# A change to a kernel

A Trainium2 kernel in raw Bass. Each change is traced through the code before it is run; then its result is given, and at the end why.

## The inputs

From the reference program:

~~~python
kernel_name = 'mk_perceiver_d1_seqx_r4_df94c9'
~~~

The reference program's inputs, by name, type and shape:

~~~text
x: float32 [1, 128, 256]
ctx_1024: float32 [1, 12544, 256]
L0_xattn_ln_l_w: float32 [256]
L0_xattn_ln_l_b: float32 [256]
L0_xattn_ln_c_w: float32 [256]
L0_xattn_ln_c_b: float32 [256]
L0_xattn_Wq: float32 [256, 1024]
L0_xattn_Wkv: float32 [256, 2048]
L0_xattn_Wo: float32 [1024, 256]
L0_xattn_bo: float32 [256]
L0_attn_Wq: float32 [256, 256]
L0_attn_bq: float32 [256]
L0_attn_Aq: float32 [8, 256]
L0_attn_Bq: float32 [256, 8]
L0_attn_Wk: float32 [256, 256]
L0_attn_bk: float32 [256]
L0_attn_Ak: float32 [8, 256]
L0_attn_Bk: float32 [256, 8]
L0_attn_Wv: float32 [256, 256]
L0_attn_bv: float32 [256]
L0_attn_Av: float32 [8, 256]
L0_attn_Bv: float32 [256, 8]
L0_attn_Wo: float32 [256, 256]
L0_attn_bo: float32 [256]
L0_attn_Ao: float32 [8, 256]
L0_attn_Bo: float32 [256, 8]
L0_ffn_weight: float8_e4m3fn [256, 256]
L0_ffn_weight_scale: float32 []
L0_ffn_bias: float32 [256]
~~~

## The kernel

This version passes the check below. Parts that the changes do not touch are left out, as marked.

~~~python
from contextlib import ExitStack
import numpy as np
import concourse.bass as bass
from concourse import mybir
ALU = mybir.AluOpType
ACT = mybir.ActivationFunctionType
AX_X = mybir.AxisListType.X
F32 = mybir.dt.float32
F32R = mybir.dt.float32r
BF16 = mybir.dt.bfloat16
U8 = mybir.dt.uint8
U16 = mybir.dt.uint16
I32 = mybir.dt.int32
FP16 = mybir.dt.float16
P = 128
EPS = 1e-5
FP8_MAX = 448.0
LORA_SCALE = 2.0
def perceiver_layer(
    nc, x, ctx, ctxT, cols, crows, Wq, WkT, Wv, Wo, bo,
    aWq, aAq, aBq, aWk, aAk, aBk, aWv, abv, aAv, aBv, aWo, abo, aAo, aBo,
    f_weight, f_scale, f_bias, out,
):
    _, N, D = x.shape
    S = ctx.shape[1]
    INNER = Wq.shape[1]
    H = 16
    DH = INNER // H
    KD = D // P
    MI = INNER // P
    TILES = S // P
    PAIRS = TILES // 2
    PASSES = 2
    HP = H // PASSES
    CH = 2
    CW = HP * P // CH
    HC = HP // CH
    ALL = PASSES * TILES
    SCALE = DH ** -0.5
    MH = MI // PASSES
    SLOTS = 4
    LAST = D - 1
    EXP_LO, EXP_HI = (float(np.float32(np.exp(np.float64(s)))) for s in (-11.0, 11.0))
    AH = 16
    AD = D // AH
    R = aAq.shape[0]
    HT = P // AD
    VW = DH + 1
    HB = 512 // VW
    assert N == P and S == TILES * P and TILES == 2 * PAIRS and D == 2 * P
    with ExitStack() as stack:
        def sb(name, shape, dt=F32):
            return stack.enter_context(nc.sbuf_tensor(name, shape, dt))
        def sem(name):
            return stack.enter_context(nc.semaphore(name))
        bank = [stack.enter_context(nc.psum_tensor(f"bank{n}", [P, 512], F32)) for n in range(8)]
        acc = [[bank[k * CH + c] for c in range(CH)] for k in range(KD)]
        sc_bank = bank[4:6]
        tr_bank = bank[6:8]
        align_pad = sb("align_pad", [P, 32])
        ident = sb("ident", [P, P])
        x_sb = sb("x_sb", [P, D])
        crow_all = sb("crow_all", [P, 2, D])
        w_row, b_row = crow_all[:, 0, :], crow_all[:, 1, :]
        lat = sb("lat", [P, D])
        latT = sb("latT", [P, KD, P])
        wq = sb("wq", [P, KD, INNER])
        wkT = sb("wkT", [P, MI, D])
        wkE = sb("wkE", [P, MI, D])
        fold_junk = sb("fold_junk", [P, D])
        fold_y = sb("fold_y", [P, MH, D])
        qT = sb("qT", [P, MI, P])
        qk_hi = sb("qk_hi", [P, KD, H * P], F32R)
        qk_lo = sb("qk_lo", [P, KD, H * P], F32R)
        x_pair = [sb(f"x_pair{s}", [P, 2, D]) for s in range(SLOTS)]
# ... lines 76 to 94 left out
        ones_row = sb("ones_row", [1, P])
# ... lines 96 to 128 left out
        wvE = sb("wvE", [P, KD, H, VW])
        def flat_of(t):
            return t[:, :, :].rearrange("p m d -> p (m d)")
        att = flat_of(wkE)[:, 0:INNER].rearrange("p (h d) -> p h d", h=H)
        attT = flat_of(wkE)[:, INNER:2 * INNER].rearrange("p (m q) -> p m q", m=MI)
        akT = flat_of(wkT).rearrange("p (k h t) -> p k h t", k=KD, h=HT)
        a_p = flat_of(wq).rearrange("p (h t) -> p h t", h=AH)
        t_flat = t_all[:, :, :, :].rearrange("p s k q -> p (s k q)")
        a_pT = t_flat[:, 0:AH * P].rearrange("p (h t) -> p h t", h=AH)
        t_rest = t_flat[:, AH * P:AH * P + 2 * KD * D].bitcast(U16).rearrange("p (n k d) -> p n k d", n=4, k=KD)
# ... lines 139 to 141 left out
        fn, fv, f_pow, f_magic = diff[0][:, 0, :], diff[0][:, 1, :], diff[1][:, 0, :], diff[1][:, 1, :]
        f_sum, y = lat, fold_junk
        hT, aqT, aoT = latT, qT[:, 0:KD, :], qT[:, KD:2 * KD, :]
        ao = sb("ao", [P, AH, AD])
        s_x = sem("x_loaded")
        s_cols = sem("cols_loaded")
        s_crows = sem("ctx_rows_loaded")
        s_wq = [sem(f"wq_half{n}_loaded") for n in range(PASSES)]
        s_wkT = [sem(f"wkT_half{n}_loaded") for n in range(PASSES)]
        s_late = sem("late_weights_loaded")
        s_const = sem("pool_constants_ready")
# ... lines 153 to 156 left out
        s_latn = sem("lat_normalised")
        s_latTp = sem("lat_transposed")
        s_latT = sem("latT_ready")
        s_fold = sem("wk_weighted")
        s_wkE = sem("wk_folded")
        s_qTp = sem("qT_computed")
        s_qT = sem("qT_ready")
        s_qkp = sem("qk_computed")
        s_qkhi = sem("qk_hi_ready")
        s_qklo = sem("qk_lo_ready")
        s_xin = [sem(f"ctx_pair{s}_loaded") for s in range(SLOTS)]
        s_tin = [sem(f"ctxT_pair{s}_loaded") for s in range(SLOTS)]
# ... lines 169 to 171 left out
        s_crstd = sem("ctx_rstd_sigma_mean_stored")
# ... lines 173 to 233 left out
        LATE = 16 * (3 + 4 * 3 + 2 + 3)
        def row(v):
            return v.rearrange("(a d) -> a d", a=1)
        def rows(w):
            return w.rearrange("(k p) n -> p k n", p=P)
        x_rows = x.rearrange("a n d -> (a n) d")
        out_rows = out.rearrange("a n d -> (a n) d")
        ctx_pairs = ctx.rearrange("a (i b s) d -> (a i) s b d", b=2, s=P)
        def head_col(h):
            m, a = h // 2, h % 2
            return (m // MH * CH + a) * CW + m % MH * P
        block = stack.enter_context(nc.Block())
        AW_BANK = (4, 5, 3, 3)
        UNROLL = 4
        LOOPED = 40
        FOLD_PAIRS = (41, 42, 43, 44)
        QK_PAIRS = (45, 46)
        WARM = 10
        def passes(eng, pair):
            for p in range(PASSES):
                pair(p, 0, 0)
                with eng.Fori(1, 1 + LOOPED, UNROLL) as i:
                    for u in range(UNROLL):
                        pair(p, i + u, 1 + u)
                for i in range(1 + LOOPED, PAIRS):
                    pair(p, i, i)
        def slot(p, phase, ahead, n):
            return (p * PAIRS + phase + ahead) % n
        def stored(p, i, ahead):
            if isinstance(i, int) and i + ahead >= PAIRS:
                p, i = p + 1, i - PAIRS
            return 4 * (i + ahead + 1) if p == 0 else 4 * PAIRS + 2 * (i + ahead + 1)
        def landed(p, i, phase, ahead, n):
            s = slot(p, phase, ahead, n)
            return (i + (p * PAIRS + ahead - s)) * (16 // n) + 16
        @block.sync
        def _(sp):
            def load(gp_slot, i):
                pick = bass.ds(i, 1)
                sp.dma_start(x_pair[gp_slot][:, :, :], ctx_pairs[pick, :, :, :].rearrange("i s b d -> (i s) b d"))\
                  .then_inc(s_xin[gp_slot], 16)
                sp.dma_start(t_pair[gp_slot], ctxT[pick, :, :, :].rearrange("i s k q -> (i s) k q"))\
                  .then_inc(s_tin[gp_slot], 16)
            def sigma_row(gp_slot, i):
                for b in range(2):
                    sp.dma_start(diff[gp_slot][0:1, 0, b * P:(b + 1) * P], sig_all[:, bass.ds(2 * i + b, 1)],
                                 allow_slow_non_contiguous=True).then_inc(s_row[gp_slot], 16)
            sp.dma_start(x_sb[:, :], x_rows).then_inc(s_x, 16)
            sp.dma_start(x_pair[0][:, :, :], ctx_pairs[0, :, :, :]).then_inc(s_xin[0], 16)
            sp.dma_start(wkT[:, 0:MH, :], WkT[:, 0:MH, :]).then_inc(s_wkT[0], 16)
            sp.dma_start(t_pair[0], ctxT[0, :, :, :]).then_inc(s_tin[0], 16)
            for n in range(1, SLOTS):
                load(n, n)
                if n == 2:
                    sp.dma_start(wkT[:, MH:MI, :], WkT[:, MH:MI, :]).then_inc(s_wkT[1], 16)
            for n in range(1, 3):
                sp.wait_ge(s_crstd, stored(0, n, 0))
                sp.wait_ge(s_diff, n + 1)
                sigma_row(n % 2, n)
            def late(dst, src):
                sp.dma_start(dst, src, allow_slow_non_contiguous=True).then_inc(s_late, 16)
            scale_all = bass.AP(f_scale.tensor, 0, [[0, P], [1, 1]])
            bias_all = bass.AP(f_bias.tensor, 0, [[0, P], [1, D]])
            late_loads = [(wv[:, :, :], rows(Wv)), (wo[:, :, :], rows(Wo)), (bo_row[:, :], row(bo))]
            for n, (w, a, b_) in enumerate(((aWq, aAq, aBq), (aWk, aAk, aBk), (aWv, aAv, aBv), (aWo, aAo, aBo))):
                late_loads += [(aw[n][:, :, :], rows(w)), (aa[n], a), (abT[n][:, :], b_.rearrange("d r -> r d"))]
            late_loads += [(abv_row[:, :], row(abv)), (abo_row[:, :], row(abo)),
                           (f_bytes[:, :, :], rows(f_weight.bitcast(U8))), (f_ws[:, :], scale_all), (f_b[:, :], bias_all)]
            assert 16 * len(late_loads) == LATE
            def pair(p, i, phase):
                gp = p * PAIRS + i
                static = isinstance(i, int)
                ended = static and p == PASSES - 1
                if not (ended and i + 4 >= PAIRS):
                    ni = i + 4 - PAIRS if static and i + 4 >= PAIRS else i + 4
                    sp.wait_ge(s_z, 2 * gp + 2)
                    load(slot(p, phase, 4, SLOTS), ni)
                if not (ended and i + 3 >= PAIRS):
                    ni = i + 3 - PAIRS if static and i + 3 >= PAIRS else i + 3
                    if p == 0 and not (static and i + 3 >= PAIRS):
                        sp.wait_ge(s_crstd, stored(p, i, 3))
                    sp.wait_ge(s_diff, gp + 4)
                    sigma_row(slot(p, phase, 3, 2), ni)
                if static and p == 0 and i > LOOPED:
                    at = (i - LOOPED - 1) * 3
                    for dst, src in late_loads[at:at + 3]:
                        late(dst, src)
            assert (PAIRS - LOOPED - 1) * 3 >= len(late_loads)
            passes(sp, pair)
            sp.wait_ge(s_out, 16)
        @block.gpsimd
        def _(pool):
            steps = [0]
            def const_step(ins):
                steps[0] += 1
                ins.then_inc(s_pstep, 1)
                pool.wait_ge(s_pstep, steps[0])
            const_step(pool.memset(ident[:, :], 0.0))
            pool.affine_select(out=ident[:, :], in_=ident[:, :], compare_op=ALU.not_equal, fill=1.0, base=0,
                               pattern=[[-1, P]], channel_multiplier=1).then_inc(s_const, 1)
            const_step(pool.memset(half_pow[:, :], 0.5))
            pool.memset(neg_half[:, :], -0.5).then_inc(s_const, 1)
            def inv_sqrt(n):
                pool.wait_ge(s_var, n)
                pool.tensor_tensor(rstd[:, :], veps[:, :], neg_half[:, 0:1], ALU.pow).then_inc(s_rstd, 1)
            def ctx_rstd(gp, s, s4, i):
                pool.wait_ge(s_cvar, gp + 1)
                pair_cols = bass.ds(2 * i, 2)
                pool.tensor_tensor(sig_all[:, pair_cols], c_veps[s][:, :], half_pow[:, :], ALU.pow).then_inc(s_crstd, 1)
                pool.tensor_tensor(c_rstd[s4][:, :], c_veps[s][:, :], neg_half[:, :], ALU.pow).then_inc(s_crstd, 1)
                pool.tensor_tensor(rstd_all[:, pair_cols], c_veps[s][:, :], neg_half[:, :], ALU.pow).then_inc(s_crstd, 1)
                pool.tensor_copy(mean_all[:, pair_cols], c_mv[s4][:, :, 0]).then_inc(s_crstd, 1)
            def ctx_again(s4, i):
                pair_cols = bass.ds(2 * i, 2)
                pool.tensor_copy(c_rstd[s4][:, :], rstd_all[:, pair_cols]).then_inc(s_crstd, 1)
                pool.tensor_copy(c_mv[s4][:, :, 0], mean_all[:, pair_cols]).then_inc(s_crstd, 1)
            def z_low(gp, s, b):
                pool.wait_ge(s_zhi, 2 * gp + b + 1)
                pool.tensor_tensor(z_lo[s][:, b, 0:LAST], z[s][:, b, 0:LAST], z_hi[s][:, b, 0:LAST].bitcast(F32),
                                   ALU.subtract).then_inc(s_zlo, 1)
            const_step(pool.memset(ones_row[:, :], 1.0))
            for s in range(2):
                const_step(pool.memset(z_hi[s][:, :, LAST:D].bitcast(F32), 1.0))
                const_step(pool.memset(z_lo[s][:, :, LAST:D].bitcast(F32), 0.0))
# ... lines 358 to 364 left out
            pool.affine_select(out=last_row[:, :], in_=last_row[:, :], compare_op=ALU.not_equal, fill=1.0,
                               base=-(P - 1), pattern=[[0, 1]], channel_multiplier=1).then_inc(s_const, 1)
            const_step(pool.memset(head_mask[:, :], 1.0))
            const_step(pool.affine_select(out=head_mask[:, :], in_=head_mask[:, :], compare_op=ALU.is_ge, fill=0.0,
                                          base=0, pattern=[[-AD, HT]], channel_multiplier=1))
            pool.affine_select(out=head_mask[:, :], in_=head_mask[:, :], compare_op=ALU.is_ge, fill=0.0,
                               base=AD - 1, pattern=[[AD, HT]], channel_multiplier=-1).then_inc(s_const, 1)
            pool.memset(av[:, :, AD:AD + 1], 1.0).then_inc(s_const, 1)
            pool.memset(foldT[:, 0, P:D], 0.0).then_inc(s_const, 1)
            def pair(p, i, phase):
                gp = p * PAIRS + i
                static = isinstance(i, int)
                over = static and i + 1 >= PAIRS
                if not (over and p == PASSES - 1):
                    z_low(gp + 1, slot(p, phase, 1, 2), 0)
                if p == 0 and not (static and i + 3 >= PAIRS):
                    ctx_rstd(gp + 3, slot(p, phase, 3, 2), slot(p, phase, 3, SLOTS), i + 3)
                elif not (static and p == PASSES - 1 and i + 3 >= PAIRS):
                    ctx_again(slot(p, phase, 3, SLOTS), i + 3 - PAIRS if static and i + 3 >= PAIRS else i + 3)
                if not (over and p == PASSES - 1):
                    z_low(gp + 1, slot(p, phase, 1, 2), 1)
# ... lines 386 to 393 left out
        def _(pe):
            def mm3(dst, hi, lo, mhi, mlo, start, stop):
                pe.matmul(dst, hi, mhi, start=start, stop=False)
                pe.matmul(dst, hi, mlo, start=False, stop=False)
                return pe.matmul(dst, lo, mhi, start=False, stop=stop)
            def scores(p, gp, s, b, c, first=False):
                g = 2 * gp + b
                if b == 0 and c == 0:
                    pe.wait_ge(s_dlo, gp + 1)
                if not first:
                    pe.wait_ge(s_exp, CH * (g - 1) + c + 1)
                cols = slice((p * CH + c) * CW, (p * CH + c + 1) * CW)
                keys = slice(b * P, (b + 1) * P)
                for k in range(KD):
                    ins = mm3(sc_bank[c][:, :], d_hi[s][:, k, keys], d_lo[s][:, k, keys], qk_hi[:, k, cols],
                              qk_lo[:, k, cols], k == 0, k == KD - 1)
                ins.then_inc(s_scores, 1)
# ... lines 411 to 419 left out
                    ins = mm3(acc[k][c][:, :], z_hi[s][:, b, ks], z_lo[s][:, b, ks], p_hi[b][c][:, :], p_lo[b][c][:, :],
                              start, stop)
                ins.then_inc(s_pv, 1)
            def q_heads(half, dst):
                pe.wait_ge(s_wq[half], 16)
                for m in range(half * MH, (half + 1) * MH):
                    for k in range(KD):
                        ins = pe.matmul(dst[:, (m % MH) * P:(m % MH + 1) * P], wq[:, k, m * P:(m + 1) * P],
                                        latT[:, k, :], start=(k == 0), stop=(k == KD - 1))
                ins.then_inc(s_qTp, 1)
            def qk_block(half, k, dsts):
                for m in range(half * MH, (half + 1) * MH):
                    for a in range(CH):
                        hd = slice(a * DH, (a + 1) * DH)
                        ins = pe.matmul(dsts[a][:, (m % MH) * P:(m % MH + 1) * P], wkE[hd, m, k * P:(k + 1) * P],
                                        qT[hd, m, :], start=True, stop=True)
                        if m % MH == MH - 1:
                            ins.then_inc(s_qkp, 1)
            def keep_warm(n):
                for _ in range(n):
                    pe.matmul(bank[5][:, 0:P], ident[:, :], ident[:, :], start=True, stop=True)
            pe.wait_ge(s_const, 1)
            keep_warm(WARM)
            pe.wait_ge(s_latn, 1)
            for k in range(KD):
                ins = pe.transpose(bank[6][:, k * P:(k + 1) * P], lat[:, k * P:(k + 1) * P], ident[:, :])
            ins.then_inc(s_latTp, 1)
            pe.wait_ge(s_latT, KD)
            q_heads(0, bank[7])
            pe.wait_ge(s_crstd, 1)
            for b in range(2):
                ins = pe.matmul(bank[4][0:1, b * P:(b + 1) * P], sig_all[:, b:b + 1], ident[:, :], start=True, stop=True)
            ins.then_inc(s_sigp, 1)
            q_heads(1, bank[6])
            pe.wait_ge(s_qT, 1)
            pe.wait_ge(s_wkE, MH)
            pe.wait_ge(s_fold, 2 * MH)
            for k in range(KD):
                qk_block(0, k, (bank[2 * k], bank[2 * k + 1]))
            pe.wait_ge(s_row0, 1)
            for c in range(CH):
                pe.wait_ge(s_qklo, KD * (c + 1))
                scores(0, 0, 0, 0, c, first=True)
            def pair(p, i, phase):
                gp = p * PAIRS + i
                static = isinstance(i, int)
                for b in range(2):
                    next_p = p + 1 if static and i == PAIRS - 1 and b == 1 else p
                    first = static and i == 0 and b == 0
                    last = static and i == PAIRS - 1 and b == 1
                    ended = last and p == PASSES - 1
                    for c in range(CH):
                        if not ended:
                            scores(next_p, gp + b, slot(p, phase, b, 2), 1 - b, c)
                        weighted_sum(gp, slot(p, phase, 0, 2), b, c, first, last, saved=p * KD if first else 0)
                if static and p == 0 and i in QK_PAIRS:
                    k = QK_PAIRS.index(i)
                    if k == 0:
                        pe.wait_ge(s_qT, 2)
                        pe.wait_ge(s_wkE, MI)
                        pe.wait_ge(s_fold, 2 * MI)
                    else:
                        pe.wait_ge(s_qklo, KD * CH + CH * k)
                    qk_block(1, k, (bank[6], bank[7]))
            passes(pe, pair)
            pe.wait_ge(s_late, LATE)
            pe.wait_ge(s_foldT, 1)
# ... lines 487 to 493 left out
            for c in range(CH):
                pe.wait_ge(s_save[c], PASSES * KD)
            for h in range(H):
                if h % (H // 2) == 0:
# ... lines 498 to 603 left out
        @block.scalar
        def _(act):
            act.dma_start(col_all[:, :], cols).then_inc(s_cols, 16)
            act.dma_start(crow_all[:, :, :], bass.AP(crows.tensor, 0, [[0, P], [D, 2], [1, D]])).then_inc(s_crows, 16)
            for n in range(PASSES):
                half = slice(n * MH * P, (n + 1) * MH * P)
                act.dma_start(wq[:, :, half], rows(Wq)[:, :, half]).then_inc(s_wq[n], 16)
            act.wait_ge(s_const, 2)
            act.activation(warm[:, :], neg_half[:, 0:1], ACT.Exp)
            def centre(m):
                act.wait_ge(s_fold, 2 * m + 1)
                act.activation(wkE[:, m, 1:D], fold_y[:, m % MH, 1:D], ACT.Identity, bias=neg_mean[:, m:m + 1],
                               scale=-float(D)).then_inc(s_wkE, 1)
            def qT_scaled(half, src):
                act.wait_ge(s_qTp, half + 1)
                act.activation(qT[:, half * MH:(half + 1) * MH, :], src[:, :].rearrange("p (m q) -> p m q", m=MH),
                               ACT.Identity, scale=SCALE).then_inc(s_qT, 1)
            def qk_high(half, k, a, src):
                act.wait_ge(s_qkp, (half * KD + k) * CH + a + 1)
                act.copy(qk_hi[:, k, (half * CH + a) * CW:(half * CH + a + 1) * CW], src[:, :]).then_inc(s_qkhi, 1)
            def d_high(n):
                act.wait_ge(s_row[1] if n else s_row0, 32 if n else 1)
                act.copy(d_hi[n][:, :, :], diff[n][:, :, :]).then_inc(s_dhi, 1)
            def exps(g, s4, b, c, first=False):
                act.wait_ge(s_scores, CH * g + c + 1)
                if not first:
                    act.wait_ge(s_plo, CH * (g - 1) + c + 1)
                act.activation(ex[c][:, :], sc_bank[c][:, :], ACT.Exp, scale=c_rstd[s4][:, b:b + 1])\
                   .then_inc(s_exp, 1)
            def p_high(g, b, c, used=True):
                act.wait_ge(s_clip, CH * g + c + 1)
                if used:
                    act.wait_ge(s_pv, CH * (g - 2) + c + 1)
                act.copy(p_hi[b][c][:, :], ex[c][:, :]).then_inc(s_phi, 1)
            def z_high(gp, s, b, used=True):
                act.wait_ge(s_z, 2 * gp + b + 1)
                if used:
                    act.wait_ge(s_pv, 2 * CH * (gp - 1))
                act.copy(z_hi[s][:, b, 0:LAST], z[s][:, b, 0:LAST]).then_inc(s_zhi, 1)
            act.wait_ge(s_cols, 16)
            act.wait_ge(s_latTp, 1)
            for k in range(KD):
                act.activation(latT[:, k, :], bank[6][:, k * P:(k + 1) * P], ACT.Identity, bias=lat_b[:, k:k + 1],
                               scale=lat_w[:, k:k + 1]).then_inc(s_latT, 1)
            centre(0)
            centre(1)
            qT_scaled(0, bank[7])
            act.wait_ge(s_sigp, 1)
            act.wait_ge(s_diff, 1)
            act.copy(diff[0][0:1, 0, :], bank[4][0:1, 0:2 * P]).then_inc(s_row0, 1)
            centre(2)
            centre(3)
            d_high(0)
            for a in range(CH):
                for k in range(KD):
                    qk_high(0, k, a, bank[2 * k + a])
            act.wait_ge(s_crstd, stored(0, 0, 0))
            for c in range(CH):
                exps(0, 0, 0, c, first=True)
                z_high(0, 0, c, used=False)
                p_high(0, 0, c, used=False)
            d_high(1)
            qT_scaled(1, bank[6])
            def pair(p, i, phase):
                gp = p * PAIRS + i
                static = isinstance(i, int)
                over = static and i == PAIRS - 1
                ended = over and p == PASSES - 1
                for b in range(2):
                    g = 2 * gp + b
                    more1 = not (ended and b == 1)
                    start = static and p == 0 and i == 0
                    if b == 1 and more1:
                        act.wait_ge(s_crstd, stored(p, i, 1))
                    for c in range(CH):
                        if c == 1 and over and b == 1:
                            act.wait_ge(s_pv, CH * g + 1)
                            for k in range(KD):
                                act.copy(sums[:, k, p * HP * P:p * HP * P + CW], acc[k][0][:, :]).then_inc(s_save[0], 1)
                        if more1:
                            exps(g + 1, slot(p, phase, b, SLOTS), 1 - b, c)
                            p_high(g + 1, 1 - b, c, used=not (start and b == 0))
                        if c != b and not ended:
                            z_high(gp + 1, slot(p, phase, 1, 2), b, used=not start)
                if static and p == 0 and i in FOLD_PAIRS:
                    centre(MH + FOLD_PAIRS.index(i))
                if static and p == 0 and i in QK_PAIRS:
                    for a in range(CH):
                        qk_high(1, QK_PAIRS.index(i), a, bank[6 + a])
            passes(act, pair)
            for n in range(4):
                half, kd = n // 2, n % 2
# ... lines 696 to 698 left out
            def effective_weights(n):
                act.wait_ge(s_awp[n], 1)
                act.copy(awE[n][:, :, :], bank[AW_BANK[n]][:, :].rearrange("p (k d) -> p k d", k=KD))\
                   .then_inc(s_awE[n], 1)
            def self_exp(n):
                act.wait_ge(s_ashift, n + 1)
                act.activation(a_p[:, 4 * n:4 * n + 4, :], a_p[:, 4 * n:4 * n + 4, :], ACT.Exp,
                               scale=AD ** -0.5).then_inc(s_aexp, 1)
            act.wait_ge(s_attTp, 1)
            act.copy(attT[:, 0:4, :], bank[4][:, :].rearrange("p (m q) -> p m q", m=4)).then_inc(s_attT0, 1)
            effective_weights(1)
            effective_weights(0)
# ... lines 711 to 737 left out
        def _(dve):
            count = [0]
            def link(ins):
                count[0] += 1
                ins.then_inc(s_dstep, 1)
                dve.wait_ge(s_dstep, count[0])
# ... lines 744 to 751 left out
            def ctx_stats(gp, i, s, b):
                dve.wait_ge(s_xin[s], i)
                dve.bn_stats(c_stats[b][:, :], x_pair[s][:, b, :]).then_inc(s_cst, 1)
            def ctx_aggr(s, b):
                dve.bn_aggr(c_mv[s][:, b, :], c_stats[b][:, :]).then_inc(s_cag, 1)
            def ctx_veps(gp, s, s4):
                dve.wait_ge(s_cag, 2 * gp + 2)
                dve.tensor_scalar(c_veps[s][:, :], c_mv[s4][:, :, 1], EPS, None, ALU.add).then_inc(s_cvar, 1)
            def tile_z(gp, s4, s, b, used=True):
                if used and b == 0:
                    dve.wait_ge(s_zlo, 2 * (gp - 1))
                dve.tensor_scalar(z[s][:, b, 0:LAST], x_pair[s4][:, b, 0:LAST], c_mv[s4][:, b, 0:1],
                                  c_rstd[s4][:, b:b + 1], ALU.subtract, ALU.mult).then_inc(s_z, 1)
            def difference(s4, s):
                dve.tensor_tensor(diff[s][:, :, :], t_pair[s4][:, 0:KD, :],
                                  t_pair[s4][:, KD, :].unsqueeze(1).to_broadcast([P, KD, 2 * P]), ALU.subtract)\
                   .then_inc(s_diff, 1)
            def d_low(gp, s):
                dve.wait_ge(s_dhi, gp + 1)
                dve.tensor_tensor(d_lo[s][:, :, :], diff[s][:, :, :], d_hi[s][:, :, :].bitcast(F32), ALU.subtract)\
                   .then_inc(s_dlo, 1)
            def clip(g, c):
                dve.wait_ge(s_exp, CH * g + c + 1)
                dve.tensor_scalar(ex[c][:, :], ex[c][:, :], EXP_LO, EXP_HI, ALU.max, ALU.min).then_inc(s_clip, 1)
            def p_low(g, b, c):
                dve.wait_ge(s_phi, CH * g + c + 1)
                dve.tensor_tensor(p_lo[b][c][:, :], ex[c][:, :], p_hi[b][c][:, :].bitcast(F32), ALU.subtract)\
                   .then_inc(s_plo, 1)
            def fold(m):
                y = fold_y[:, m % MH, :]
                dve.scalar_tensor_tensor(y, wkT[:, m, :], -1.0 / D, w_row, ALU.mult, ALU.mult,
                                         accum_out=neg_mean[:, m:m + 1]).then_inc(s_fold, 1)
                if m:
                    dve.wait_ge(s_fold, 2 * m)
                dve.scalar_tensor_tensor(fold_junk[:, :], wkT[:, m, :], 1.0, b_row, ALU.mult, ALU.mult,
                                         accum_out=wkE[:, m, 0:1]).then_inc(s_fold, 1)
            def qk_low(n, half, k, a, src):
                cols = slice((half * CH + a) * CW, (half * CH + a + 1) * CW)
                dve.wait_ge(s_qkhi, n + 1)
                dve.tensor_tensor(qk_lo[:, k, cols], src[:, :], qk_hi[:, k, cols].bitcast(F32), ALU.subtract)\
                   .then_inc(s_qklo, 1)
            def first_stats(n):
                for b in range(2):
                    ctx_stats(n, 16, n, b)
                for b in range(2):
                    dve.wait_ge(s_cst, 2 * n + b + 1)
                    ctx_aggr(n, b)
                if n == 2:
                    dve.wait_ge(s_crstd, stored(0, 0, 0))
                ctx_veps(n, n % 2, n)
            dve.wait_ge(s_x, 16)
# ... lines 803 to 806 left out
            dve.wait_ge(s_rstd, 1)
            dve.tensor_scalar(lat[:, :], x_sb[:, :], mv[:, 0:1], rstd[:, 0:1], ALU.subtract, ALU.mult)\
               .then_inc(s_latn, 1)
            first_stats(0)
            dve.wait_ge(s_wkT[0], 16)
            dve.wait_ge(s_crows, 16)
            fold(0)
            fold(1)
            dve.wait_ge(s_tin[0], 16)
            difference(0, 0)
            fold(2)
            fold(3)
            first_stats(1)
            d_low(0, 0)
            for a in range(CH):
                for k in range(KD):
                    qk_low(KD * a + k, 0, k, a, bank[2 * k + a])
            dve.wait_ge(s_crstd, stored(0, 0, 0))
            for c in range(CH):
                tile_z(0, 0, 0, c, used=False)
                if c == 1:
                    dve.wait_ge(s_tin[1], 16)
                    difference(1, 1)
                clip(0, c)
                p_low(0, 0, c)
            first_stats(2)
            d_low(1, 1)
            dve.wait_ge(s_tin[2], 16)
            dve.wait_ge(s_dlo, 1)
            difference(2, 0)
            def pair(p, i, phase):
# ... lines 838 to 885 left out
                if static and p == 0 and i in FOLD_PAIRS:
                    if i == FOLD_PAIRS[0]:
                        dve.wait_ge(s_wkT[1], 16)
                    fold(MH + FOLD_PAIRS.index(i))
                if static and p == 0 and i in QK_PAIRS:
                    for a in range(CH):
                        qk_low(KD * CH + CH * QK_PAIRS.index(i) + a, 1, QK_PAIRS.index(i), a, bank[6 + a])
                if static and p == PASSES - 1 and i == PAIRS - 3:
                    fold_weights()
            def fold_weights():
                dve.wait_ge(s_const, 6)
                dve.wait_ge(s_cols, 16)
                dve.tensor_copy(identb[:, :], ident[:, :])
                link(dve.scalar_tensor_tensor(neg_w_last[:, :], ctx_w[:, 1:2], -1.0, last_row[:, :], ALU.mult, ALU.mult))
                dve.tensor_scalar(foldT[:, 0, 0:P], ident[:, :], ctx_w[:, 0:1], None, ALU.mult)
                dve.tensor_scalar(foldT[:, 1, 0:P], ident[:, :], 0.0, neg_w_last[:, 0:1], ALU.mult, ALU.add)
                link(dve.tensor_scalar(foldT[:, 1, P:D], ident[:, :], ctx_w[:, 1:2], neg_w_last[:, 0:1], ALU.mult, ALU.add))
                for k in range(KD):
                    ins = dve.tensor_copy(foldT[:, k, D - 1:D], ctx_b[:, k:k + 1])
                ins.then_inc(s_foldT, 1)
# ... lines 906 to 920 left out
            def per_head(t, n, w):
                return t.unsqueeze(2).to_broadcast([P, n, w])
# ... lines 923 to 970 left out
            link(dve.tensor_tensor(f_sum[:, :], fv[:, :], f_magic[:, :], ALU.add))
            dve.tensor_tensor(f_q[:, :], f_sum[:, :], f_magic[:, :], ALU.subtract).then_inc(s_fq, 1)
            dve.tensor_tensor(f_row_scale[:, :], f_xs[:, :], f_ws[:, :], ALU.mult)
            link(dve.tensor_tensor(x2b[:, :], x2[:, :], f_b[:, :], ALU.add))
# ... lines 975 to 977 left out
PRE = "L0_xattn_"
_OUTS = [((1, 128, 256), 'float32')]
def kernel(**inputs):
# ... lines 981 to 983 left out
    given = {name: np.asarray(v) for name, v in inputs.items()}
    D = given["x"].shape[-1]
    ctx = given["ctx_1024"]
    S = ctx.shape[1]
    INNER = given[PRE + "Wq"].shape[1]
    keys_T = ctx.reshape(S // (2 * P), 2 * P, D // P, P).transpose(0, 3, 2, 1)
    first = np.broadcast_to(ctx.reshape(S // (2 * P), 1, 1, 2 * P, D)[..., 0], (S // (2 * P), P, 1, 2 * P))
    vectors = [given[n] for n in (PRE + "ln_l_w", PRE + "ln_l_b", PRE + "ln_c_w", PRE + "ln_c_b",
                                  "L0_attn_bq", "L0_attn_bk")]
    laid = dict(
        x=given["x"], ctx=ctx, ctxT=np.concatenate([keys_T, first], axis=2),
        cols=np.concatenate([v.reshape(D // P, P).T for v in vectors], axis=1),
        crows=np.stack([given[PRE + "ln_c_w"], given[PRE + "ln_c_b"]]),
        Wq=given[PRE + "Wq"],
        WkT=given[PRE + "Wkv"][:, 0:INNER].T.reshape(INNER // P, P, D).transpose(1, 0, 2),
        Wv=given[PRE + "Wkv"][:, INNER:2 * INNER],
        Wo=given[PRE + "Wo"], bo=given[PRE + "bo"])
# ... lines 1001 to 1006 left out
    laid.update(f_weight=given["L0_ffn_weight"], f_scale=given["L0_ffn_weight_scale"], f_bias=given["L0_ffn_bias"])
    arrays, args = {}, {}
    for name, v in laid.items():
        a = np.ascontiguousarray(v)
        arrays[f"in_{name}_dram"] = a
        args[name] = nc.dram_tensor(f"in_{name}_dram", a.shape, mybir.dt.from_np(a.dtype), kind="ExternalInput").ap()
    for i, (shape, dtype) in enumerate(_OUTS):
        dt = mybir.dt.from_np(np.dtype(dtype))
        args["out"] = nc.dram_tensor(f"out_{i}_dram", shape, dt, kind="ExternalOutput").ap()
# ... lines 1016 to 1019 left out
~~~

## The check

Each version is built for the chip and then run in the instruction-level simulator with its race detector on. The run must end, and the outputs must be finite and agree with the reference within bounds. A version can fail by a data race, a semaphore race, a deadlock, NaN or inf, wrong values, a read of memory that it has not written, or a refusal by the build. The simulator fills memory that was never written with NaN and refuses most reads of bytes that still belong to an earlier tile. The race detector takes semaphore waits and drains, with what follows from them, as order. Queue order serves between TensorE's matmuls and transposes, except in the row-tile case below; on another engine it does not order a compute instruction's write after an earlier compute instruction's read, whatever the distance. It also counts as data races, when nothing orders them, two engines on one PSUM bank and 32-partition quadrant, reads included; two matmuls from different row tiles of one tiling mode into one bank and quadrant; and two Pool instructions in which different Q7 cores both read or both write the same 16 partitions, the cores being counted from each operand's start partition. A wait on an engine's compute instruction covers its earlier compute instructions. Most reads of SBUF or PSUM bytes last written under another tensor's name are refused, padding included.

## Change 1, to the kernel above

~~~diff
--- before.py
+++ after.py
@@ -22,8 +22,8 @@
     f_weight, f_scale, f_bias, out,
 ):
     _, N, D = x.shape
-    S = ctx.shape[1]
-    INNER = Wq.shape[1]
+    PAIRS, INNER = ctx.shape[0], WkT.shape[1] * P
+    S = PAIRS * 2 * P
     H = 16
     DH = INNER // H
     KD = D // P
@@ -38,6 +38,7 @@
     ALL = PASSES * TILES
     SCALE = DH ** -0.5
     MH = MI // PASSES
+    CM = MH // CH
     SLOTS = 4
     LAST = D - 1
     EXP_LO, EXP_HI = (float(np.float32(np.exp(np.float64(s)))) for s in (-11.0, 11.0))
@@ -53,18 +54,19 @@
             return stack.enter_context(nc.sbuf_tensor(name, shape, dt))
         def sem(name):
             return stack.enter_context(nc.semaphore(name))
-        bank = [stack.enter_context(nc.psum_tensor(f"bank{n}", [P, 512], F32)) for n in range(8)]
+        wide = [stack.enter_context(nc.psum_tensor(f"wide{n}", [P, 2, 512], F32)) for n in range(4)]
+        bank = [wide[n // 2][:, n % 2, :] for n in range(8)]
         acc = [[bank[k * CH + c] for c in range(CH)] for k in range(KD)]
         sc_bank = bank[4:6]
-        tr_bank = bank[6:8]
         align_pad = sb("align_pad", [P, 32])
         ident = sb("ident", [P, P])
         x_sb = sb("x_sb", [P, D])
         crow_all = sb("crow_all", [P, 2, D])
+        crow_one = sb("crow_one", [1, 2 * D])
         w_row, b_row = crow_all[:, 0, :], crow_all[:, 1, :]
         lat = sb("lat", [P, D])
         latT = sb("latT", [P, KD, P])
-        wq = sb("wq", [P, KD, INNER])
+        wq = sb("wq", [P, PASSES, KD, MH * P])
         wkT = sb("wkT", [P, MI, D])
         wkE = sb("wkE", [P, MI, D])
         fold_junk = sb("fold_junk", [P, D])
@@ -132,7 +134,7 @@
         att = flat_of(wkE)[:, 0:INNER].rearrange("p (h d) -> p h d", h=H)
         attT = flat_of(wkE)[:, INNER:2 * INNER].rearrange("p (m q) -> p m q", m=MI)
         akT = flat_of(wkT).rearrange("p (k h t) -> p k h t", k=KD, h=HT)
-        a_p = flat_of(wq).rearrange("p (h t) -> p h t", h=AH)
+        a_p = wq[:, :, :, :].rearrange("p n k m -> p (n k m)").rearrange("p (h t) -> p h t", h=AH)
         t_flat = t_all[:, :, :, :].rearrange("p s k q -> p (s k q)")
         a_pT = t_flat[:, 0:AH * P].rearrange("p (h t) -> p h t", h=AH)
         t_rest = t_flat[:, AH * P:AH * P + 2 * KD * D].bitcast(U16).rearrange("p (n k d) -> p n k d", n=4, k=KD)
@@ -142,7 +144,7 @@
         fn, fv, f_pow, f_magic = diff[0][:, 0, :], diff[0][:, 1, :], diff[1][:, 0, :], diff[1][:, 1, :]
         f_sum, y = lat, fold_junk
         hT, aqT, aoT = latT, qT[:, 0:KD, :], qT[:, KD:2 * KD, :]
-        ao = sb("ao", [P, AH, AD])
+        ao = fold_y[:, 0, :].rearrange("p (h d) -> p h d", h=AH)
         s_x = sem("x_loaded")
         s_cols = sem("cols_loaded")
         s_crows = sem("ctx_rows_loaded")
@@ -157,6 +159,8 @@
         s_latn = sem("lat_normalised")
         s_latTp = sem("lat_transposed")
         s_latT = sem("latT_ready")
+        s_crowp = sem("ctx_rows_on_all_partitions")
+        s_crow = sem("ctx_rows_ready")
         s_fold = sem("wk_weighted")
         s_wkE = sem("wk_folded")
         s_qTp = sem("qT_computed")
@@ -238,17 +242,18 @@
             return w.rearrange("(k p) n -> p k n", p=P)
         x_rows = x.rearrange("a n d -> (a n) d")
         out_rows = out.rearrange("a n d -> (a n) d")
-        ctx_pairs = ctx.rearrange("a (i b s) d -> (a i) s b d", b=2, s=P)
         def head_col(h):
             m, a = h // 2, h % 2
-            return (m // MH * CH + a) * CW + m % MH * P
+            return (m // CM * CM + a) * CM * P + m % CM * P
         block = stack.enter_context(nc.Block())
         AW_BANK = (4, 5, 3, 3)
         UNROLL = 4
         LOOPED = 40
         FOLD_PAIRS = (41, 42, 43, 44)
         QK_PAIRS = (45, 46)
-        WARM = 10
+        Q_BANK = (bank[7], bank[5])
+        QK_WIDE = ((wide[0], wide[1]), (wide[3], wide[0]))
+        CHUNK_M = [range(c * CM, (c + 1) * CM) for c in range(CH)]
         def passes(eng, pair):
             for p in range(PASSES):
                 pair(p, 0, 0)
@@ -270,7 +275,7 @@
         def _(sp):
             def load(gp_slot, i):
                 pick = bass.ds(i, 1)
-                sp.dma_start(x_pair[gp_slot][:, :, :], ctx_pairs[pick, :, :, :].rearrange("i s b d -> (i s) b d"))\
+                sp.dma_start(x_pair[gp_slot][:, :, :], ctx[pick, :, :, :].rearrange("i s b d -> (i s) b d"))\
                   .then_inc(s_xin[gp_slot], 16)
                 sp.dma_start(t_pair[gp_slot], ctxT[pick, :, :, :].rearrange("i s k q -> (i s) k q"))\
                   .then_inc(s_tin[gp_slot], 16)
@@ -279,9 +284,10 @@
                     sp.dma_start(diff[gp_slot][0:1, 0, b * P:(b + 1) * P], sig_all[:, bass.ds(2 * i + b, 1)],
                                  allow_slow_non_contiguous=True).then_inc(s_row[gp_slot], 16)
             sp.dma_start(x_sb[:, :], x_rows).then_inc(s_x, 16)
-            sp.dma_start(x_pair[0][:, :, :], ctx_pairs[0, :, :, :]).then_inc(s_xin[0], 16)
-            sp.dma_start(wkT[:, 0:MH, :], WkT[:, 0:MH, :]).then_inc(s_wkT[0], 16)
+            sp.dma_start(x_pair[0][:, :, :], ctx[0, :, :, :]).then_inc(s_xin[0], 16)
+            sp.dma_start(wq[:, 0, :, :], Wq[:, 0, :, :]).then_inc(s_wq[0], 16)
             sp.dma_start(t_pair[0], ctxT[0, :, :, :]).then_inc(s_tin[0], 16)
+            sp.dma_start(wq[:, 1, :, :], Wq[:, 1, :, :]).then_inc(s_wq[1], 16)
             for n in range(1, SLOTS):
                 load(n, n)
                 if n == 2:
@@ -331,6 +337,7 @@
             const_step(pool.memset(ident[:, :], 0.0))
             pool.affine_select(out=ident[:, :], in_=ident[:, :], compare_op=ALU.not_equal, fill=1.0, base=0,
                                pattern=[[-1, P]], channel_multiplier=1).then_inc(s_const, 1)
+            const_step(pool.memset(ones_row[:, :], 1.0))
             const_step(pool.memset(half_pow[:, :], 0.5))
             pool.memset(neg_half[:, :], -0.5).then_inc(s_const, 1)
             def inv_sqrt(n):
@@ -351,7 +358,6 @@
                 pool.wait_ge(s_zhi, 2 * gp + b + 1)
                 pool.tensor_tensor(z_lo[s][:, b, 0:LAST], z[s][:, b, 0:LAST], z_hi[s][:, b, 0:LAST].bitcast(F32),
                                    ALU.subtract).then_inc(s_zlo, 1)
-            const_step(pool.memset(ones_row[:, :], 1.0))
             for s in range(2):
                 const_step(pool.memset(z_hi[s][:, :, LAST:D].bitcast(F32), 1.0))
                 const_step(pool.memset(z_lo[s][:, :, LAST:D].bitcast(F32), 0.0))
@@ -420,46 +426,58 @@
                     ins = mm3(acc[k][c][:, :], z_hi[s][:, b, ks], z_lo[s][:, b, ks], p_hi[b][c][:, :], p_lo[b][c][:, :],
                               start, stop)
                 ins.then_inc(s_pv, 1)
-            def q_heads(half, dst):
-                pe.wait_ge(s_wq[half], 16)
-                for m in range(half * MH, (half + 1) * MH):
+            def q_heads(half, ms, dst):
+                for m in ms:
                     for k in range(KD):
-                        ins = pe.matmul(dst[:, (m % MH) * P:(m % MH + 1) * P], wq[:, k, m * P:(m + 1) * P],
-                                        latT[:, k, :], start=(k == 0), stop=(k == KD - 1))
+                        ins = pe.matmul(dst[:, m * P:(m + 1) * P], wq[:, half, k, m * P:(m + 1) * P], latT[:, k, :],
+                                        start=(k == 0), stop=(k == KD - 1))
                 ins.then_inc(s_qTp, 1)
-            def qk_block(half, k, dsts):
-                for m in range(half * MH, (half + 1) * MH):
-                    for a in range(CH):
+            def qk_block(half, k, ms, dsts):
+                for m in ms:
+                    for a in range(2):
                         hd = slice(a * DH, (a + 1) * DH)
-                        ins = pe.matmul(dsts[a][:, (m % MH) * P:(m % MH + 1) * P], wkE[hd, m, k * P:(k + 1) * P],
-                                        qT[hd, m, :], start=True, stop=True)
-                        if m % MH == MH - 1:
+                        ins = pe.matmul(dsts[a][:, m * P:(m + 1) * P], wkE[hd, half * MH + m, k * P:(k + 1) * P],
+                                        qT[hd, half * MH + m, :], start=True, stop=True)
+                        if m == ms[-1]:
                             ins.then_inc(s_qkp, 1)
             def keep_warm(n):
                 for _ in range(n):
                     pe.matmul(bank[5][:, 0:P], ident[:, :], ident[:, :], start=True, stop=True)
             pe.wait_ge(s_const, 1)
-            keep_warm(WARM)
+            keep_warm(6)
+            pe.wait_ge(s_const, 2)
+            pe.wait_ge(s_crows, 16)
+            pe.matmul(bank[4][:, 0:2 * D], ones_row[:, :], crow_one[:, :], start=True, stop=True).then_inc(s_crowp, 1)
+            keep_warm(3)
             pe.wait_ge(s_latn, 1)
             for k in range(KD):
                 ins = pe.transpose(bank[6][:, k * P:(k + 1) * P], lat[:, k * P:(k + 1) * P], ident[:, :])
             ins.then_inc(s_latTp, 1)
+            pe.wait_ge(s_wq[0], 16)
             pe.wait_ge(s_latT, KD)
-            q_heads(0, bank[7])
+            for c in range(CH):
+                q_heads(0, CHUNK_M[c], Q_BANK[c])
+            pe.wait_ge(s_crow, 1)
             pe.wait_ge(s_crstd, 1)
             for b in range(2):
                 ins = pe.matmul(bank[4][0:1, b * P:(b + 1) * P], sig_all[:, b:b + 1], ident[:, :], start=True, stop=True)
             ins.then_inc(s_sigp, 1)
-            q_heads(1, bank[6])
-            pe.wait_ge(s_qT, 1)
-            pe.wait_ge(s_wkE, MH)
-            pe.wait_ge(s_fold, 2 * MH)
-            for k in range(KD):
-                qk_block(0, k, (bank[2 * k], bank[2 * k + 1]))
+            for c in range(CH):
+                pe.wait_ge(s_qT, c + 1)
+                pe.wait_ge(s_wkE, CM * (c + 1))
+                pe.wait_ge(s_fold, 2 * CM * (c + 1))
+                for k in range(KD):
+                    if (c, k) == (1, 1):
+                        pe.wait_ge(s_qklo, 1)
+                    qk_block(0, k, CHUNK_M[c], [QK_WIDE[c][k][:, a, :] for a in range(2)])
             pe.wait_ge(s_row0, 1)
             for c in range(CH):
                 pe.wait_ge(s_qklo, KD * (c + 1))
                 scores(0, 0, 0, 0, c, first=True)
+                if c == 0:
+                    pe.wait_ge(s_wq[1], 16)
+                    q_heads(1, range(MH), bank[3])
+            pe.wait_ge(s_qT, CH + 1)
             def pair(p, i, phase):
                 gp = p * PAIRS + i
                 static = isinstance(i, int)
@@ -475,12 +493,12 @@
                 if static and p == 0 and i in QK_PAIRS:
                     k = QK_PAIRS.index(i)
                     if k == 0:
-                        pe.wait_ge(s_qT, 2)
+                        pe.wait_ge(s_qT, CH + 1)
                         pe.wait_ge(s_wkE, MI)
                         pe.wait_ge(s_fold, 2 * MI)
                     else:
                         pe.wait_ge(s_qklo, KD * CH + CH * k)
-                    qk_block(1, k, (bank[6], bank[7]))
+                    qk_block(1, k, range(MH), (bank[6], bank[7]))
             passes(pe, pair)
             pe.wait_ge(s_late, LATE)
             pe.wait_ge(s_foldT, 1)
@@ -604,23 +622,23 @@
         @block.scalar
         def _(act):
             act.dma_start(col_all[:, :], cols).then_inc(s_cols, 16)
-            act.dma_start(crow_all[:, :, :], bass.AP(crows.tensor, 0, [[0, P], [D, 2], [1, D]])).then_inc(s_crows, 16)
-            for n in range(PASSES):
-                half = slice(n * MH * P, (n + 1) * MH * P)
-                act.dma_start(wq[:, :, half], rows(Wq)[:, :, half]).then_inc(s_wq[n], 16)
+            act.dma_start(crow_one[:, :], crows.rearrange("(a n) d -> a (n d)", a=1)).then_inc(s_crows, 16)
+            act.dma_start(wkT[:, 0:MH, :], WkT[:, 0:MH, :]).then_inc(s_wkT[0], 16)
             act.wait_ge(s_const, 2)
             act.activation(warm[:, :], neg_half[:, 0:1], ACT.Exp)
             def centre(m):
                 act.wait_ge(s_fold, 2 * m + 1)
                 act.activation(wkE[:, m, 1:D], fold_y[:, m % MH, 1:D], ACT.Identity, bias=neg_mean[:, m:m + 1],
                                scale=-float(D)).then_inc(s_wkE, 1)
-            def qT_scaled(half, src):
-                act.wait_ge(s_qTp, half + 1)
-                act.activation(qT[:, half * MH:(half + 1) * MH, :], src[:, :].rearrange("p (m q) -> p m q", m=MH),
+            def qT_scaled(n, first, ms, src):
+                act.wait_ge(s_qTp, n + 1)
+                act.activation(qT[:, first + ms[0]:first + ms[-1] + 1, :],
+                               src[:, ms[0] * P:(ms[-1] + 1) * P].rearrange("p (m q) -> p m q", m=len(ms)),
                                ACT.Identity, scale=SCALE).then_inc(s_qT, 1)
-            def qk_high(half, k, a, src):
-                act.wait_ge(s_qkp, (half * KD + k) * CH + a + 1)
-                act.copy(qk_hi[:, k, (half * CH + a) * CW:(half * CH + a + 1) * CW], src[:, :]).then_inc(s_qkhi, 1)
+            def qk_high(counted, half, k, c, src):
+                act.wait_ge(s_qkp, counted)
+                act.copy(qk_hi[:, k, (half * CH + c) * CW:(half * CH + c + 1) * CW].rearrange("p (a q) -> p a q", a=2),
+                         src[:, :, c * CM * P:(c + 1) * CM * P]).then_inc(s_qkhi, 1)
             def d_high(n):
                 act.wait_ge(s_row[1] if n else s_row0, 32 if n else 1)
                 act.copy(d_hi[n][:, :, :], diff[n][:, :, :]).then_inc(s_dhi, 1)
@@ -640,6 +658,8 @@
                 if used:
                     act.wait_ge(s_pv, 2 * CH * (gp - 1))
                 act.copy(z_hi[s][:, b, 0:LAST], z[s][:, b, 0:LAST]).then_inc(s_zhi, 1)
+            act.wait_ge(s_crowp, 1)
+            act.copy(crow_all[:, :, :], bank[4][:, 0:2 * D].rearrange("p (n d) -> p n d", n=2)).then_inc(s_crow, 1)
             act.wait_ge(s_cols, 16)
             act.wait_ge(s_latTp, 1)
             for k in range(KD):
@@ -647,23 +667,25 @@
                                scale=lat_w[:, k:k + 1]).then_inc(s_latT, 1)
             centre(0)
             centre(1)
-            qT_scaled(0, bank[7])
+            for c in range(CH):
+                qT_scaled(c, 0, CHUNK_M[c], Q_BANK[c])
             act.wait_ge(s_sigp, 1)
             act.wait_ge(s_diff, 1)
             act.copy(diff[0][0:1, 0, :], bank[4][0:1, 0:2 * P]).then_inc(s_row0, 1)
-            centre(2)
-            centre(3)
             d_high(0)
-            for a in range(CH):
+            for c in range(CH):
                 for k in range(KD):
-                    qk_high(0, k, a, bank[2 * k + a])
+                    qk_high(2 * (KD * c + k + 1), 0, k, c, QK_WIDE[c][k])
+                if c == 0:
+                    centre(2)
+                    centre(3)
             act.wait_ge(s_crstd, stored(0, 0, 0))
             for c in range(CH):
                 exps(0, 0, 0, c, first=True)
                 z_high(0, 0, c, used=False)
                 p_high(0, 0, c, used=False)
             d_high(1)
-            qT_scaled(1, bank[6])
+            qT_scaled(CH, MH, range(MH), bank[3])
             def pair(p, i, phase):
                 gp = p * PAIRS + i
                 static = isinstance(i, int)
@@ -688,8 +710,9 @@
                 if static and p == 0 and i in FOLD_PAIRS:
                     centre(MH + FOLD_PAIRS.index(i))
                 if static and p == 0 and i in QK_PAIRS:
-                    for a in range(CH):
-                        qk_high(1, QK_PAIRS.index(i), a, bank[6 + a])
+                    k = QK_PAIRS.index(i)
+                    for c in range(CH):
+                        qk_high(2 * (KD * CH + k + 1), 1, k, c, wide[3])
             passes(act, pair)
             for n in range(4):
                 half, kd = n // 2, n % 2
@@ -785,10 +808,11 @@
                     dve.wait_ge(s_fold, 2 * m)
                 dve.scalar_tensor_tensor(fold_junk[:, :], wkT[:, m, :], 1.0, b_row, ALU.mult, ALU.mult,
                                          accum_out=wkE[:, m, 0:1]).then_inc(s_fold, 1)
-            def qk_low(n, half, k, a, src):
-                cols = slice((half * CH + a) * CW, (half * CH + a + 1) * CW)
-                dve.wait_ge(s_qkhi, n + 1)
-                dve.tensor_tensor(qk_lo[:, k, cols], src[:, :], qk_hi[:, k, cols].bitcast(F32), ALU.subtract)\
+            def qk_low(half, k, c, src, high):
+                cols = slice((half * CH + c) * CW, (half * CH + c + 1) * CW)
+                dve.wait_ge(s_qkhi, high)
+                dve.tensor_tensor(qk_lo[:, k, cols].rearrange("p (a q) -> p a q", a=2), src[:, :, c * CM * P:(c + 1) * CM * P],
+                                  qk_hi[:, k, cols].rearrange("p (a q) -> p a q", a=2).bitcast(F32), ALU.subtract)\
                    .then_inc(s_qklo, 1)
             def first_stats(n):
                 for b in range(2):
@@ -807,28 +831,29 @@
             dve.wait_ge(s_rstd, 1)
             dve.tensor_scalar(lat[:, :], x_sb[:, :], mv[:, 0:1], rstd[:, 0:1], ALU.subtract, ALU.mult)\
                .then_inc(s_latn, 1)
-            first_stats(0)
             dve.wait_ge(s_wkT[0], 16)
-            dve.wait_ge(s_crows, 16)
+            dve.wait_ge(s_crow, 1)
             fold(0)
             fold(1)
+            first_stats(0)
             dve.wait_ge(s_tin[0], 16)
             difference(0, 0)
             fold(2)
             fold(3)
+            d_low(0, 0)
+            for c in range(CH):
+                for k in range(KD):
+                    qk_low(0, k, c, QK_WIDE[c][k], KD * c + k + 1)
+            dve.wait_ge(s_crstd, stored(0, 0, 0))
+            tile_z(0, 0, 0, 0, used=False)
+            clip(0, 0)
+            tile_z(0, 0, 0, 1, used=False)
             first_stats(1)
-            d_low(0, 0)
-            for a in range(CH):
-                for k in range(KD):
-                    qk_low(KD * a + k, 0, k, a, bank[2 * k + a])
-            dve.wait_ge(s_crstd, stored(0, 0, 0))
-            for c in range(CH):
-                tile_z(0, 0, 0, c, used=False)
-                if c == 1:
-                    dve.wait_ge(s_tin[1], 16)
-                    difference(1, 1)
-                clip(0, c)
-                p_low(0, 0, c)
+            p_low(0, 0, 0)
+            dve.wait_ge(s_tin[1], 16)
+            difference(1, 1)
+            clip(0, 1)
+            p_low(0, 0, 1)
             first_stats(2)
             d_low(1, 1)
             dve.wait_ge(s_tin[2], 16)
@@ -888,8 +913,9 @@
                         dve.wait_ge(s_wkT[1], 16)
                     fold(MH + FOLD_PAIRS.index(i))
                 if static and p == 0 and i in QK_PAIRS:
-                    for a in range(CH):
-                        qk_low(KD * CH + CH * QK_PAIRS.index(i) + a, 1, QK_PAIRS.index(i), a, bank[6 + a])
+                    k = QK_PAIRS.index(i)
+                    for c in range(CH):
+                        qk_low(1, k, c, wide[3], KD * CH + CH * (k + 1))
                 if static and p == PASSES - 1 and i == PAIRS - 3:
                     fold_weights()
             def fold_weights():
@@ -986,15 +1012,16 @@
     ctx = given["ctx_1024"]
     S = ctx.shape[1]
     INNER = given[PRE + "Wq"].shape[1]
+    pairs = ctx.reshape(S // (2 * P), 2, P, D).transpose(0, 2, 1, 3)
     keys_T = ctx.reshape(S // (2 * P), 2 * P, D // P, P).transpose(0, 3, 2, 1)
     first = np.broadcast_to(ctx.reshape(S // (2 * P), 1, 1, 2 * P, D)[..., 0], (S // (2 * P), P, 1, 2 * P))
     vectors = [given[n] for n in (PRE + "ln_l_w", PRE + "ln_l_b", PRE + "ln_c_w", PRE + "ln_c_b",
                                   "L0_attn_bq", "L0_attn_bk")]
     laid = dict(
-        x=given["x"], ctx=ctx, ctxT=np.concatenate([keys_T, first], axis=2),
+        x=given["x"], ctx=pairs, ctxT=np.concatenate([keys_T, first], axis=2),
         cols=np.concatenate([v.reshape(D // P, P).T for v in vectors], axis=1),
         crows=np.stack([given[PRE + "ln_c_w"], given[PRE + "ln_c_b"]]),
-        Wq=given[PRE + "Wq"],
+        Wq=given[PRE + "Wq"].reshape(D // P, P, 2, INNER // 2).transpose(1, 2, 0, 3),
         WkT=given[PRE + "Wkv"][:, 0:INNER].T.reshape(INNER // P, P, D).transpose(1, 0, 2),
         Wv=given[PRE + "Wkv"][:, INNER:2 * INNER],
         Wo=given[PRE + "Wo"], bo=given[PRE + "bo"])
~~~

### Trace

1. Hunks in order.
   - Sizes: `PAIRS, INNER` now come from ctx and WkT. `CM = MH // CH` is new.
   - PSUM: four `wide` tensors [P,2,512], with `bank` as slices of them. `tr_bank` is dropped.
   - SBUF: `crow_one` is added, `wq` becomes [P,2,KD,512], `a_p` is flattened from it, and `ao` aliases `fold_y[:,0,:]`.
   - Semaphores `s_crowp` and `s_crow` are new.
   - `head_col`, `Q_BANK`, `QK_WIDE` and `CHUNK_M` change or appear.
   - sync: ctx indexing; the wq loads move here and wkT half 0 moves to scalar.
   - gpsimd: the `ones_row` memset moves earlier.
   - PE: a crow broadcast matmul, chunked q and qk blocks, and q half 1 into bank 3.
   - ACT: the crow copy, chunked `qT_scaled` and `qk_high`, and `centre(2)`, `centre(3)` later.
   - DVE: `qk_low` is reindexed; `first_stats(0)` and `first_stats(1)` move.
   - Host: the ctx and Wq layouts.

2. Sizes. `qk_block` takes two 64-row heads per m, so DH=64, INNER=1024, MI=8, MH=4, CM=2, CW=512. WkT is laid as [128, 8, 256], so `WkT.shape[1] * P` = 1024. Host ctx `reshape(S/256,2,P,D).transpose(0,2,1,3)` is (i,s,b,d), which matches `ctx[pick...]"i s b d -> (i s) b d"`. Wq `reshape(2,128,2,512).transpose(1,2,0,3)` is (p,half,k,n), matching `wq[:, half, k, m*P:...]` with m in 0..3. The flattened wq has 2048 elements = 16×128 for `a_p`.

3. PSUM size: 4 tensors × 4 KiB = 16 KiB, exactly 8 banks. Each matmul still writes a slice in one bank: the largest is 512 fp32 columns, one full bank. ACT and DVE read [P,2,256] across two banks; the Trainium skill's advanced-details page says one instruction may read multiple PSUM banks. DVE `qk_low` has one PSUM input and one SBUF input, which is legal.

4. SBUF: `crow_one` adds 2 KiB per partition and the removed `ao` gives back 1 KiB (256 fp32). Growth is about 1 KiB, and the total cannot be formed.

5. Who writes the crow operands? `ones_row` is memset through `const_step`, completed before `neg_half` raises s_const to 2; PE waits `s_const, 2`. `crow_one` comes by DMA, with `s_crows, 16` waited by PE. The shapes are lhsT [1,128] and rhs [1,512], output bank 4, start=True. ACT waits `s_crowp, 1`, copies into `crow_all` and raises s_crow. DVE waits `s_crow, 1` before `fold(0)`. The flattening order n,d is the same on both sides. Closed.

6. Bank 4 next: PE writes the sigma row after `pe.wait_ge(s_crow, 1)`, so the ACT read is over. ACT reads it after s_sigp. Scores c=0 write bank 4 after `s_row0, 1`. Bank 5 holds warm matmuls with no reader, then q chunk 1 in columns 256:512; ACT reads that in `qT_scaled(1,...)`. Scores c=1 come after `s_qT, 2` and s_row0, both later than that read.

7. qk banks, first half. c=0 writes wide0 (banks 0,1) at k=0 and wide1 (2,3) at k=1, columns 0:256. c=1, k=0 writes wide3 (6,7), columns 256:512. Could ACT still be reading bank 6 (latT) or bank 7 (q chunk 0)? PE has waited `s_qT, 2`, after both. c=1, k=1 writes wide0 again after `s_qklo, 1`, meaning DVE `qk_low(0,0,0)` has finished, and that one itself waited `s_qkhi` 1. No overlap.

8. Row tiles: a=0 takes rows 0–63 into `[:,0,:]` and a=1 takes rows 64–127 into `[:,1,:]`. These are separate banks in every call (0/1, 2/3, 6/7, 0/1), so two row tiles never share a bank.

9. s_qkp counts: each block raises it twice, at m=ms[-1] for a=0,1. The waits `2*(KD*c+k+1)` are 2,4,6,8; the production is 2,4,6,8. Half 1 waits `2*(4+k+1)` = 10,12, matching. DVE waits on s_qkhi are 1,2,3,4, then 6 and 8. In half 1 both ACT copies of wide3 finish before either DVE read starts, so ACT and DVE never meet on banks 6,7. PE before k=1 waits s_qklo ≥ 6 = 4+2, which drains wide3. In half 0, ACT runs one wide tensor ahead of DVE: wide0/wide1/wide3/wide0 against one step behind, always different banks.

10. Column layout: chunk c of half writes at (half*2+c)*512 + a*256 + (m%2)*128. `head_col` gives (m//2)*512 + a*256 + (m%2)*128. For h=5: m=2, a=1, column 512+256 = 768; the writer uses half 0, c=1, a=1, mm=0, also 768. For h=15: m=7, a=1, (3)*512+256+128 = 1920, and the writer gives the same.

11. Bank 3 for q half 1: issued after scores c=0, whose wait `s_qklo, KD` = 2 covers DVE's wide1 read. ACT reads it after s_qTp 3 (chunks gave 2). PE waits `s_qT, CH + 1` before `pair`, so the acc write to bank 3 follows. Banks 0,1 were released by `s_qklo, 4`. Half 1's wait of `CH + 1` = 3 matches the third increment.

12. Is there a startup cycle? PE c=1 needs s_wkE 4, from `centre(2)`, `centre(3)`, which ACT runs after `qk_high` c=0 (s_qkp 4). PE supplied those at c=0, where it needs of s_wkE only 2 and of s_fold only 4. `centre(2)` needs s_fold 5; DVE reaches `fold(2)` after `difference(0,0)`, which needs a DMA only. `d_low(0,0)` needs s_dhi 1; ACT does `d_high(0)` before any qk copy, needing s_row0, i.e. s_sigp and s_diff 1. s_sigp needs s_crstd 1 from `first_stats(0)`, which DVE runs before `difference`. It unwinds.

13. The later start: DVE `clip(0,0)` needs s_exp 1, needing scores c=0 with qklo 2. `first_stats(1)` follows and raises s_cvar to 2. ACT `p_high` c=0 needs s_clip 1; c=1 needs s_scores 2, issued before PE blocks on s_qT 3. ACT `d_high(1)` needs the sigma DMA, which needs s_crstd 8 and s_diff 2. DVE gives s_diff 2 after `p_low(0,0,0)`, which needs only s_phi 1. Then ACT performs `qT_scaled(CH, ...)` and PE proceeds. Pool's order of `ctx_rstd` and first `z_low` is in left-out lines. `z_low` 0 needs s_zhi 1..2, which depends on neither `ctx_rstd(1)` nor the reverse, so either order runs.

14. Hazards in the DVE reorder: `c_stats` is rewritten by `first_stats(1)` after `ctx_veps(0)` waited s_cag 2, so the earlier bn_aggr reads are complete. `c_veps[0]` reuse keeps its s_crstd wait. `p_low` reads ex after s_phi, which itself follows s_clip. `difference(2,0)` overwrites diff[0] after `s_dlo, 1` and s_dhi.

15. `ao` on `fold_y[:,0,:]`: the last reader in printed code is `centre(4)` at pair 41 of pass 0, followed by dozens of ACT-to-DVE waits before the tail. The name is consistent since it is a view. Lines 139–141 and the tail uses of `ao` and `fold_y` are left out, as are the bodies of `weighted_sum`, `save_chunk1` and `effective_weights` (in part).

16. Weighing: counts, banks and layouts agree throughout, and no fault was met. The riskiest new access is the c=1, k=1 write to wide0, closed by `pe.wait_ge(s_qklo, 1)`. The `ao` alias is the residual unseen risk. The forecast is that the version passes.

Verdict before the run: it passes the check (chance of passing: 84 in 100).

### Result

The version passed the check.

## Why change 1 passed

A near version failed with a data race:

~~~text
PsumBankConflict: PSUM bank conflict (core 0): DVE READ(wide3) and the earlier Activation READ(wide3) both use PSUM bank 6, partitions 0-31, and nothing orders them: the earlier instruction is Activation instruction #493 and engine DVE is only synchronized with Activation instructions through #492.
Prior Instruction I-3481 : ACT TensorCopy wait:S[qk_computed]>=10 out=[dt.float32r@qk_hi_set+1536:[[4096, 128], [1, 512]]] in=[dt.float32@wide3_set+256:[[1024, 128], [512, 2], [1, 256]]]  update:S[qk_hi_ready]++1
[cut]
~~~

From that version to this one:

~~~diff
--- before.py
+++ after.py
@@ -809,7 +809,7 @@
                 dve.scalar_tensor_tensor(fold_junk[:, :], wkT[:, m, :], 1.0, b_row, ALU.mult, ALU.mult,
                                          accum_out=wkE[:, m, 0:1]).then_inc(s_fold, 1)
-            def qk_low(n, half, k, c, src):
+            def qk_low(half, k, c, src, high):
                 cols = slice((half * CH + c) * CW, (half * CH + c + 1) * CW)
-                dve.wait_ge(s_qkhi, n + 1)
+                dve.wait_ge(s_qkhi, high)
                 dve.tensor_tensor(qk_lo[:, k, cols].rearrange("p (a q) -> p a q", a=2), src[:, :, c * CM * P:(c + 1) * CM * P],
                                   qk_hi[:, k, cols].rearrange("p (a q) -> p a q", a=2).bitcast(F32), ALU.subtract)\
@@ -844,5 +844,5 @@
             for c in range(CH):
                 for k in range(KD):
-                    qk_low(KD * c + k, 0, k, c, QK_WIDE[c][k])
+                    qk_low(0, k, c, QK_WIDE[c][k], KD * c + k + 1)
             dve.wait_ge(s_crstd, stored(0, 0, 0))
             tile_z(0, 0, 0, 0, used=False)
@@ -916,5 +916,5 @@
                     k = QK_PAIRS.index(i)
                     for c in range(CH):
-                        qk_low(KD * CH + CH * k + c, 1, k, c, wide[3])
+                        qk_low(1, k, c, wide[3], KD * CH + CH * (k + 1))
                 if static and p == PASSES - 1 and i == PAIRS - 3:
                     fold_weights()
~~~

The easy break is `wide3` in the second half. One `qk_block(1, k, range(MH), (bank[6], bank[7]))` fills it. ACT then reads it twice through `qk_high(..., c, wide[3])`, and DVE reads it twice. Both chunks' reads span banks 6 and 7, so their different columns separate nothing.

The new call passes `KD * CH + CH * (k + 1)`, which is 6 for k=0 and 8 for k=1. Both ACT copies are therefore finished before the first DVE read. PE refills only after `pe.wait_ge(s_qklo, KD * CH + CH * k)`, 6 at k=1.

The near version waited for `n + 1` with `n = KD * CH + CH * k + c`, so 5 for the first read. The message shows ACT copy I-3481, waiting for `qk_computed` 10 and reading `wide3_set+256` into `qk_hi_set+1536`: half 1, k=0, c=1. That is the sixth copy. DVE was synchronized only through the one before it.

The rule comes from the check and the message: two engines on one PSUM bank and quadrant need an order, reads included. The Trainium skill's PSUM page agrees, counting ScalarE-read with VectorE-read as a collision that corrupts data. The near version on a chip was not run.

In the first half the wait of `KD * c + k + 1` suffices, because consecutive copies use different wide tensors and PE's `s_qklo, 1` guards the return to `wide0`.

The trace in hindsight. The forecast was right. Step 9 decided it: waits of 6 and 8 put both ACT copies of `wide3` before either DVE read, exactly what the near version lacked.

Step 9 is false in one detail: "ACT runs one wide tensor ahead of DVE". ACT can be two ahead, reading `wide3` once `s_qkp` is 6 while DVE still reads `wide0`. The banks still differ, and the second `wide0` copy needs `s_qkp` 8, which follows `s_qklo` 1.

Step 16 ranked the `wide0` refill as riskiest, while the failing neighbour broke at `wide3`, already closed in step 9.

Step 13's Pool order and step 15's tail uses of `ao` rested on left-out lines; the pass settles both for the simulator. Step 15 also counts `effective_weights` among the bodies left out in part, but its scalar definition is printed whole, and no printed line names `save_chunk1`; the forecast did not rest on either.

To carry over. When per-bank PSUM tensors become one tensor spanning banks and two engines each read it in chunks that share a bank and quadrant, check that every such pair of reads is ordered, as here by the second engine's first wait covering the first engine's last chunk of that fill, not merely the matching chunk.
